# A change to a kernel

A Trainium2 kernel in raw Bass. Each change is traced through the code before it is run; then its result is given, and at the end why.

## The inputs

From the reference program:

~~~python
kernel_name = 'mk_xattn_ffn_d4_seqx_r8_79cab8'
~~~

The reference program's inputs, by name, type and shape:

~~~text
x: float32 [2, 512, 128]
ctx_1024: float32 [2, 77, 128]
mask_Bx1x1xS2_ik0: int32 [2, 1, 1, 77]
mask_1x1xSxS2_fk0: float32 [1, 1, 512, 77]
mask_Bx1xS2_ik1: int32 [2, 1, 77]
L0_xattn_fc_w: float32 [128, 128]
L0_xattn_fc_b: float32 [128]
L0_ffn_W1: float32 [512, 128]
L0_ffn_b1: float32 [512]
L0_ffn_W2: float32 [128, 512]
L0_ffn_b2: float32 [128]
L1_xattn_Wq: float32 [128, 1024]
L1_xattn_bq: float32 [1024]
L1_xattn_Wk: float32 [128, 1024]
L1_xattn_bk: float32 [1024]
L1_xattn_Wv: float32 [128, 1024]
L1_xattn_bv: float32 [1024]
L1_xattn_Wo: float32 [1024, 128]
L1_xattn_bo: float32 [128]
L1_ffn_gate_w: float32 [512, 128]
L1_ffn_up_w: float32 [512, 128]
L1_ffn_down_w: float32 [128, 512]
L1_ffn_s_in: float32 [1]
L1_ffn_s_in_down: float32 [1]
L2_xattn_Wq: float32 [128, 128]
L2_xattn_bq: float32 [128]
L2_xattn_Wk: float32 [128, 128]
L2_xattn_bk: float32 [128]
L2_xattn_Wv: float32 [128, 128]
L2_xattn_bv: float32 [128]
L2_xattn_Wp: float32 [128, 128]
L2_xattn_bp: float32 [128]
L2_ffn_ln1_w: float32 [4, 128]
L2_ffn_ln2_w: float32 [4, 128]
L2_ffn_wq: float32 [4, 128, 1024]
L2_ffn_wk: float32 [4, 128, 256]
L2_ffn_wv: float32 [4, 128, 256]
L2_ffn_wo: float32 [4, 1024, 128]
L2_ffn_wr: float32 [4, 128, 8]
L2_ffn_wg: float32 [4, 8, 128, 256]
L2_ffn_wu: float32 [4, 8, 128, 256]
L2_ffn_wd: float32 [4, 8, 256, 128]
L3_ffn_gate_w: float32 [8, 128]
L3_ffn_w1: float32 [8, 512, 128]
L3_ffn_w2: float32 [8, 128, 512]
L3_ffn_w3: float32 [8, 512, 128]
~~~

## The kernel

This version passes the check below. Parts that the changes do not touch are left out, as marked.

~~~python
from contextlib import ExitStack
import numpy as np
import concourse.bass as bass
# ... lines 4 to 9 stand in the diff
ACT = mybir.ActivationFunctionType
AX = mybir.AxisListType
P = 128
NB, S = 2, 512
TPH = S // P
NT = NB * TPH
SC = 77
NH = 16
HK = NH * SC
NCH = -(-HK // P)
LASTCH = HK - (NCH - 1) * P
HPB = 6
L = 4
NG = 4
HD = 64
NE = 8
# ... lines 26 to 29 left out
BLOCK = 16
STOP = 8
# ... lines 32 to 48 stand in the diff
        spread = sb("spread", [SC, NH, SC])
        half_power = sb("half_power", [P, TPH])
        rope = sb("rope", [P, 4, S])
        expert_id = sb("expert_id", [P, NT, NE])
        expert_id_i = sb("expert_id_i", [P, NT, NE], I32)
# ... lines 54 to 84 left out
        xnT = sb("xnT", [P, NT * P])
# ... lines 86 to 90 left out
        keyB = sb("keyB", [P, NB, NH, SC])
        valB = sb("valB", [P, NCH, NB, P])
        probs = sb("probs", [P, 2, HK])
# ... lines 94 to 96 left out
        big = sb("big", [P, NH * 512])
        probsT = big[:, 0:NCH * 512].rearrange("p (c n) -> p c n", c=NCH)
        qbig = sb("qbig", [P, 8, NB * S])
        ohead = sb("ohead", [P, 8, S])
# ... lines 101 to 115 left out
        nvt = big[:, 0:3 * 1536].rearrange("p (i n) -> p i n", i=3)
        levels = qbig[:, 4:8, :].rearrange("p a n -> p (a n)").bitcast(BF16).rearrange("p (i n) -> p i n", n=512)
        wq_bf, wT_bf = levels[:, 0:3, :], levels[:, 3:6, :]
        xqT_bf, hq_bf, hqT_bf, xq_bf = levels[:, 6:8, :], levels[:, 8:10, :], levels[:, 10:12, :], levels[:, 12, :]
        sgate, hid = ohead[:, 0:2, :], ohead[:, 2:4, :]
# ... lines 121 to 141 stand in the diff
        top_i = sb("top_i", [P, NT, NE], U32)
        top_f = sb("top_f", [P, NT, 2])
        rt = sb("rt", [P, 4, NT])
        hot = sb("hot", [P, 4, NT, NE])
        hbits = sb("hbits", [P, NT, NE])
        hbits2 = sb("hbits2", [P, 2, NT, NE])
        comb = sb("comb", [P, NE, NT])
        ld_x, ld_c, ld_0, ld_f, ld_1, ld_n, ld_2, ld_3 = (
            sem(n) for n in ("ld_x", "ld_ctx", "ld_l0", "ld_ffn0", "ld_l1", "ld_nvfp4", "ld_l2", "ld_misc"))
        consts_pool = sem("consts_pool")
        consts_dve = sem("consts_dve")
        link_d, link_p, sq_summed = sem("link_dve"), sem("link_pool"), sem("squares_summed")
        ln_stats, ln_rstd, xn_ready = sem("ln_stats"), sem("ln_rstd"), sem("xn_ready")
        tp_full, xnT_ready = sem("tp_full"), sem("xnT_ready")
        biased, x_updated = sem("biased"), sem("x_updated")
        y_full = sem("block_out_full")
        prep_full, prep_free = sem("prep_full"), sem("prep_free")
        s_full, s_free, sub_done, exp_done = sem("scores_full"), sem("scores_free"), sem("shifted"), sem("exp_done")
        rec_done, pn_done, tr_full, pT_ready = sem("rec_done"), sem("probs_normed"), sem("probsT_full"), sem("probsT_ready")
        av_full, oT_ready = sem("av_full"), sem("oT_ready")
        q_full, q_ready = sem("q_full"), sem("q_ready")
        h_full, h_ready = sem("h_full"), sem("h_ready")
        w_sums, gamma_full, gamma_ready = sem("weight_sums"), sem("gamma_full"), sem("gamma_ready")
        keys_cleared = sem("keys_cleared")
        tr1_full, pT1_ready, av1_full, oT1_ready = (sem(n) for n in ("probs1T_full", "probs1T_ready", "values1_full", "out1_ready"))
        wmax_ready, gmax_ready, wq_ready, wT_full, wT_ready = (sem(n) for n in ("wmax_ready", "gmax_ready", "wq_ready", "wT_full", "wT_ready"))
        xq_ready, xqT_full, xqT_ready = sem("xq_ready"), sem("xqT_full"), sem("xqT_ready")
        gu_full, silu_done, hid_done, hq_ready, hqT_full, hqT_ready = (sem(n) for n in ("gate_up_full", "silu_done", "hid_done", "hq_ready", "hqT_full", "hqT_ready"))
        ld_aw, ld_wo = sem("ld_attn_w"), sem("ld_wo")
        ld_mw = [sem(f"ld_expert_w_slot{k}") for k in range(2)]
# ... lines 172 to 180 stand in the diff
        sc3_full, sc3_shift, exp3, pn3, tr3, pT3_ready = (sem(n) for n in ("sc3_full", "sc3_shift", "exp3", "pn3", "tr3_full", "pT3_ready"))
        stored = sem("stored")
# ... lines 183 to 191 left out
        def tok(n):
            return slice(n * P, (n + 1) * P)
        def three_banks(n_banks):
# ... lines 195 to 200 stand in the diff
            sp.dma_start(x[:, :, :], a["x"].rearrange("b (t p) d -> p (b t) d", p=P)).then_inc(ld_x, 16)
            sp.dma_start(ctxT[:, :, :], a["ctxT"]).then_inc(ld_c, 16)
# ... lines 203 to 221 left out
            sp.dma_start(rope[:, :, :], a["rope"]).then_inc(ld_3, 16)
            sp.dma_start(ln_w[:, :, :], a["ln_w"]).then_inc(ld_3, 16)
            sp.dma_start(router[:, :, :], a["router"]).then_inc(ld_3, 16)
            sp.dma_start(router3[:, :], a["router3"]).then_inc(ld_3, 16)
            sp.dma_start(mask3_i[:, :, :], a["mask3"].partition_broadcast(P)).then_inc(ld_3, 16)
# ... lines 227 to 248 stand in the diff
            sp.wait_ge(stored, 16)
        @block.gpsimd
        def _(pool):
            link = Link(pool, link_p)
            link(pool.memset(ident[:, :], 0.0))
# ... lines 254 to 259 stand in the diff
                                    fill=0.0, base=0, pattern=[[-8, NH]], channel_multiplier=1))
            link(pool.affine_select(out=head_of_feature[:, :], in_=head_of_feature[:, :], compare_op=ALU.is_ge,
# ... lines 262 to 268 left out
            link(pool.memset(causal_bf[:, :], 0.0))
            pool.affine_select(out=causal_bf[:, :], in_=causal_bf[:, :], compare_op=ALU.is_ge, fill=-1e9,
# ... lines 271 to 278 stand in the diff
                cols = slice(TPH * h, TPH * (h + 1))
                link(pool.tensor_scalar(var_eps[:, cols], mean_var[:, cols, 1], EPS, None, ALU.add))
                pool.tensor_tensor(rstd[:, cols], var_eps[:, cols], half_power[:, :], ALU.pow).then_inc(ln_rstd, 1)
            def add_bias(k, n, h):
# ... lines 283 to 286 left out
                pool.tensor_tensor(half(xb, h), half(x, h),
                                   bias_row[:, n, :].unsqueeze(1).broadcast_to([P, TPH, P]),
                                   ALU.add).then_inc(biased, 1)
            def norm_probs(u):
                pool.wait_ge(rec_done, u + 1)
                pr = probs[:, u % 2, :].rearrange("p (h k) -> p h k", k=SC)
                pool.tensor_tensor(pr, pr, rowrec[:, u % 2, :].unsqueeze(2).broadcast_to([P, NH, SC]),
                                   ALU.mult).then_inc(pn_done, 1)
# ... lines 295 to 303 left out
            if STOP > 1:
                for h in range(NB):
                    add_bias(2 + h, 1, h)
                    if STOP > 2:
                        if h == 0:
                            pool.wait_ge(s_full, NT)
                            pool.memset(keyB[:, :, :, :], 0.0).then_inc(keys_cleared, 1)
# ... lines 311 to 318 left out
            if STOP > 3:
                pool.wait_ge(wmax_ready, 1)
                pool.partition_all_reduce(gmax[:, :], wmax[:, :], P, bass.bass_isa.ReduceOp.max).then_inc(gmax_ready, 1)
# ... lines 322 to 335 left out
            def gather_experts(m, base):
                for k in range(2):
                    for h in range(NB):
                        pool.wait_ge(m["weighted"], (base + k) * 2 + h + 1)
# ... lines 340 to 362 stand in the diff
                        gather_experts(moe2, l * NE + ee * 2)
            if STOP > 6:
                for h in range(NB):
                    rsqrt(13 + h, h, link)
            if STOP > 7:
                for h in range(NB):
                    rsqrt(15 + h, h, link)
                with pool.Fori(0, NE // 2) as ee:
                    gather_experts(moe3, ee * 2)
        @block.tensor
        def _(pe):
# ... lines 374 to 380 left out
            def spread_values(src, n):
                flat = spread[:, :, :].rearrange("k h j -> k (h j)")
                for c in range(NCH):
                    rows = P if c < NCH - 1 else LASTCH
# ... lines 385 to 396 left out
            def turn_probs(u, n):
# ... lines 398 to 400 left out
                for c in range(NCH):
                    rows = P if c < NCH - 1 else LASTCH
# ... lines 403 to 405 left out
            def attend(h, u0, n0, k, w):
# ... lines 407 to 414 left out
                for c in range(NCH):
                    rows = P if c < NCH - 1 else LASTCH
# ... lines 417 to 606 left out
            def rms_features(n, h):
                pe.wait_ge(rms_xn, n + 1)
                if h == 1:
                    pe.wait_ge(rms_xT, n)
# ... lines 611 to 617 left out
            def experts(m, ld, pair, nc_, cols, hbuf):
                F = nc_ * P
                for k in range(2):
                    w = stream[:, k * cols:(k + 1) * cols]
                    ex = pair * 2 + k
                    pe.wait_ge(ld[k], pair * 16 + 16)
                    for h in range(NB):
                        for c in range(nc_):
                            i = nc_ * h + c
                            if i >= 2:
                                pe.wait_ge(m["h_mul"], ex * (2 * nc_) + i - 1)
                            pe.matmul(bank[i % 2], w[:, c * P:(c + 1) * P], xnT[:, h * S:(h + 1) * S],
                                      start=True, stop=True)
                            pe.matmul(bank[3 + i % 2], w[:, F + c * P:F + (c + 1) * P], xnT[:, h * S:(h + 1) * S],
                                      start=True, stop=True).then_inc(m["up_full"], 1)
                    for h in range(NB):
                        pe.wait_ge(m["h_mul"], ex * (2 * nc_) + nc_ * (h + 1))
                        for t in range(TPH):
                            for c in range(nc_):
                                mm = pe.matmul(bank[5 + h][:, tok(t)], hbuf[:, h, c, tok(t)],
# ... lines 638 to 704 stand in the diff
                    for h in range(NB):
                        for t in range(TPH):
                            for j in range(8):
                                mm = pe.matmul(bank[h][:, tok(t)], oT2[:, j, h * S + t * P:h * S + (t + 1) * P],
                                               wo_sb[:, j, :], start=(j == 0), stop=(j == 7))
                        mm.then_inc(ao_full, 1)
                    for h in range(NB):
                        rms_features(l * 4 + 2 + h, h)
                    pe.wait_ge(rms_xT, l * 4 + 4)
# ... lines 714 to 743 left out
        def _(act):
            def features_out(k, h):
                act.wait_ge(tp_full, k)
                nc.scalar.copy(xnT[:, h * S:(h + 1) * S], bank[7]).then_inc(xnT_ready, 1)
# ... lines 748 to 770 left out
            if STOP > 1:
                act.wait_ge(ld_f, 48)
                for h in range(NB):
                    features_out(3 + h, h)
                    for c in range(4):
                        act.wait_ge(h_full, 4 * h + c + 1)
                        nc.scalar.activation(dense_h[:, h, c, :], bank[c], ACT.Relu,
                                             bias=b1c[:, c:c + 1]).then_inc(h_ready, 1)
            if STOP > 2:
# ... lines 780 to 782 left out
                def query_out(h, j, b):
                    act.wait_ge(q_full, 8 * h + j + 1)
                    nc.scalar.activation(qbig[:, j, h * S:(h + 1) * S], bank[b], ACT.Identity,
                                         bias=l1bqk[:, 0, j:j + 1]).then_inc(q_ready, 1)
                for j in range(8):
                    query_out(0, j, 3 + j % 4)
                for h in range(NB):
# ... lines 790 to 802 left out
                    for j in range(8):
                        act.wait_ge(av1_full, 8 * h + j + 1)
                        nc.scalar.copy(ohead[:, j, :], bank[5 + j % 2]).then_inc(oT1_ready, 1)
            if STOP > 3:
                for m in range(3):
                    act.wait_ge(wT_full, m + 1)
                    nc.scalar.copy(wT_bf[:, m, :], bank[m].bitcast(BF16)[:, 0:512]).then_inc(wT_ready, 1)
                def input_out(h):
                    act.wait_ge(xqT_full, h + 1)
                    nc.scalar.copy(xqT_bf[:, h, :], bank[7].bitcast(BF16)[:, 0:512]).then_inc(xqT_ready, 1)
                input_out(0)
                for n in range(NT + 1):
# ... lines 815 to 822 left out
                    if n >= 1:
                        act.wait_ge(hqT_full, n)
                        nc.scalar.copy(hqT_bf[:, (n - 1) % 2, :], bank[4].bitcast(BF16)[:, 0:512]).then_inc(hqT_ready, 1)
            if STOP > 4:
                for h in range(NB):
                    features_out(7 + h, h)
                for h in range(NB):
                    act.wait_ge(q_full, 17 + h)
                    nc.scalar.activation(qbig[:, 0, h * S:(h + 1) * S], bank[h], ACT.Identity,
                                         bias=l2bqk[:, 0:1]).then_inc(q_ready, 1)
                for h in range(NB):
                    attend(h, 2 * NT + TPH * h, NT + TPH * h, 8.0 ** -0.5)
            def rms_out(l, which, h):
                n = l * 4 + 2 * which + h
                act.wait_ge(rms_tp, n + 1)
                nc.scalar.activation(xnT[:, h * S:(h + 1) * S], bank[7], ACT.Copy,
                                     scale=ln_now[:, which:which + 1]).then_inc(rms_xT, 1)
            def experts(m, base, nc_):
                for k in range(2):
                    for i in range(2 * nc_):
                        n = (base + k) * (2 * nc_) + i
                        act.wait_ge(m["up_full"], n + 1)
# ... lines 845 to 879 stand in the diff
                    nc.scalar.activation(rt[:, 1, :], rt[:, 0, :], ACT.Exp).then_inc(top_exp, 1)
                    with act.Fori(0, NE // 2) as ee:
                        experts(moe2, l * NE + ee * 2, 2)
            if STOP > 6:
                for h in range(NB):
                    features_out(9 + h, h)
                for h in range(NB):
                    act.wait_ge(sc3_shift, h + 1)
                    nc.scalar.activation(probs[:, h, 0:TPH * SC], probs[:, h, 0:TPH * SC], ACT.Exp).then_inc(exp3, 1)
                for h in range(NB):
                    act.wait_ge(tr3, h + 1)
                    nc.scalar.copy(probs1T[:, h, :], bank[3 + h][0:SC, :]).then_inc(pT3_ready, 1)
            if STOP > 7:
                for h in range(NB):
                    features_out(11 + h, h)
                act.wait_ge(top_gap, L + 1)
                nc.scalar.activation(hot[:, 0:2, :, :], hot[:, 0:2, :, :], ACT.Exp).then_inc(top_exp, 1)
# ... lines 897 to 899 left out
        def _(dve):
# ... lines 901 to 915 left out
            def place_values(n):
                for c in range(NCH):
                    rows = P if c < NCH - 1 else LASTCH
# ... lines 919 to 1036 left out
            if STOP > 2:
# ... lines 1038 to 1040 left out
                for n in range(12):
                    dve.wait_ge(prep_full, P1 + n + 1)
                    if n < 8:
                        for e in range(2):
                            rows = slice(64 * e, 64 * e + 64)
# ... lines 1046 to 1137 left out
            def rms_half(n, h):
                for t in range(TPH * h, TPH * (h + 1)):
                    ins = nc.vector.scalar_tensor_tensor(xn[:, t, :], y[:, t, :], 1.0, y[:, t, :], ALU.mult, ALU.mult,
                                                         accum_out=sq_sum[:, t:t + 1])
# ... lines 1142 to 1144 left out
                nc.vector.tensor_scalar(var_eps[:, cols], sq_sum[:, cols], 1.0 / P, EPS, ALU.mult,
                                        ALU.add).then_inc(sq_ready, 1)
# ... lines 1147 to 1150 left out
            def add_clipped(n, h, src):
                nc.vector.tensor_tensor(half(y, h), half(y, h), src, ALU.add).then_inc(y_sum, 1)
# ... lines 1153 to 1158 left out
            def top_two(link, gap_sem=None):
# ... lines 1160 to 1165 left out
                if gap_sem is not None:
# ... lines 1167 to 1171 left out
            def blend(w1, w2, link):
                link(nc.vector.tensor_tensor(hot[:, 2, :, :], hot[:, 2, :, :], w1.unsqueeze(2).broadcast_to([P, NT, NE]), ALU.mult))
                link(nc.vector.tensor_tensor(hot[:, 3, :, :], hot[:, 3, :, :], w2.unsqueeze(2).broadcast_to([P, NT, NE]), ALU.mult))
                return nc.vector.tensor_tensor(comb[:, :, :].rearrange("p e t -> p t e"), hot[:, 2, :, :],
                                               hot[:, 3, :, :], ALU.add)
            def experts(m, base, e0, nc_, hbuf):
                for k in range(2):
                    for i in range(2 * nc_):
                        n = (base + k) * (2 * nc_) + i
                        dve.wait_ge(m["silu"], n + 1)
                        nc.vector.tensor_tensor(hbuf[:, i // nc_, i % nc_, :], bank[3 + i % 2], sil[:, i % 2, :],
                                                ALU.mult).then_inc(m["h_mul"], 1)
# ... lines 1184 to 1195 stand in the diff
                dve.wait_ge(xn_ready, 12)
                with dve.Fori(0, L) as l:
# ... lines 1198 to 1234 stand in the diff
                        rms_half(l * 4 + 2 + h, h)
                    rlink = Link(dve, link_r, l * ROUTER_LINKS)
# ... lines 1237 to 1241 left out
                    rlink(nc.vector.tensor_scalar(rt[:, 2, :], rt[:, 1, :], 1.0, None, ALU.add))
                    rlink(nc.vector.reciprocal(rt[:, 2, :], rt[:, 2, :]))
                    rlink(nc.vector.tensor_tensor(rt[:, 3, :], rt[:, 2, :], rt[:, 1, :], ALU.mult))
                    blend(rt[:, 2, :], rt[:, 3, :], rlink).then_inc(link_r, 1)
                    assert rlink.n + 1 == ROUTER_LINKS, rlink.n
                    with dve.Fori(0, NE // 2) as ee:
# ... lines 1248 to 1254 stand in the diff
                    dve.wait_ge(x_updated, 11 + h)
                    if STOP > 6:
                        norm_half(13 + h, h, x)
            if STOP > 6:
                link(nc.vector.tensor_scalar(keep3[:, :, :], mask3_i[:, :, :], 0.0, None, ALU.not_equal))
                link(nc.vector.tensor_scalar(fill3[:, :, :], keep3[:, :, :], 1e10, -1e10, ALU.mult, ALU.add))
                DROP = 0.1 / (P * 256)
                for h in range(NB):
# ... lines 1263 to 1269 left out
                    nc.vector.tensor_tensor(pr, pr, rowmax[:, h, 0:TPH].unsqueeze(2).broadcast_to([P, TPH, SC]),
                                            ALU.subtract).then_inc(sc3_shift, 1)
                for h in range(NB):
# ... lines 1273 to 1277 left out
                    nc.vector.tensor_tensor(pr, pr, rowrec[:, h, 0:TPH].unsqueeze(2).broadcast_to([P, TPH, SC]),
                                            ALU.mult).then_inc(pn3, 1)
# ... lines 1280 to 1283 left out
            if STOP > 7:
                dve.wait_ge(lg_full, L + 1)
# ... lines 1286 to 1300 left out
                nc.vector.tensor_tensor(keep[:, 1, :, :], keep[:, 1, :, :], g1, ALU.subtract).then_inc(top_gap, 1)
                dve.wait_ge(top_gap, L + 1)
                dve.wait_ge(top_exp, L + 1)
                link(nc.vector.tensor_tensor(hot[:, 0:2, :, :].rearrange("p i t e -> p i (t e)"),
                                             hot[:, 0:2, :, :].rearrange("p i t e -> p i (t e)"),
                                             keep[:, :, :, :].rearrange("p i t e -> p i (t e)"), ALU.mult))
                link(nc.vector.tensor_reduce(rt[:, 0:2, :], hot[:, 0:2, :, :], AX.X, ALU.add))
                link(nc.vector.reciprocal(rt[:, 2:4, :], rt[:, 0:2, :]))
                link(blend(rt[:, 2, :], rt[:, 3, :], link))
# ... lines 1310 to 1316 stand in the diff
    a["x"] = v["x"]
    c = v["ctx_1024"]
# ... lines 1319 to 1347 left out
    def swapped(w):
# ... lines 1349 to 1371 left out
~~~

## The check

Each version is built for the chip and then run in the instruction-level simulator with its race detector on. The run must end, and the outputs must be finite and agree with the reference within bounds. A version can fail by a data race, a semaphore race, a deadlock, NaN or inf, wrong values, a read of memory that it has not written, or a refusal by the build. The simulator fills memory that was never written with NaN and refuses most reads of bytes that still belong to an earlier tile.

## Change 1, to the kernel above

~~~diff
--- before.py
+++ after.py
@@ -4,6 +4,7 @@
 from concourse import mybir
 F32 = mybir.dt.float32
 BF16 = mybir.dt.bfloat16
+F16 = mybir.dt.float16
 U32 = mybir.dt.uint32
 I32 = mybir.dt.int32
 ALU = mybir.AluOpType
@@ -32,17 +33,21 @@
 AW = dict(q=0, qs=256, k=512, ks=640, v=768)
 AW_COLS = 832
 UNITS = NB * 2 * TPH * 2
+AHEAD = 3
+SLOTS = 4
+ITEMS = 13
 def transformer_program(nc, a, out):
     with ExitStack() as ctx:
         def sb(name, shape, dt=F32):
             return ctx.enter_context(nc.sbuf_tensor(name, shape, dt))
         def sem(name):
             return ctx.enter_context(nc.semaphore(name))
-        bank = [ctx.enter_context(nc.psum_tensor(f"bank{i}", [P, 512], F32)) for i in range(5)]
-        scores3 = ctx.enter_context(nc.psum_tensor("scores3", [P, 3, 512], F32))
-        bank = [scores3[:, 0, :], scores3[:, 1, :], scores3[:, 2, :]] + [b[:, :] for b in bank]
+        psum = ctx.enter_context(nc.psum_tensor("psum", [P, 8, 512], F32))
+        scores3 = psum[:, 0:3, :]
+        bank = [psum[:, i, :] for i in range(8)]
         ident = sb("ident", [P, P])
         ident_bf = sb("ident_bf", [P, P], BF16)
+        ident_h = sb("ident_h", [P, P], F16)
         causal_bf = sb("causal_bf", [P, P], BF16)
         head_of_feature = sb("head_of_feature", [P, NH])
         head_of_pair = sb("head_of_pair", [P, NCH, NH])
@@ -121,21 +126,24 @@
         aw = wide[:, 0, 0:AW_COLS]
         wo_sb = wide[:, 1, :].rearrange("p (j n) -> p j n", j=8)
         stream = wide[:, 2:5, :].rearrange("p a n -> p (a n)")
-        qT, kT = qbig[:, 0:2, :], qbig[:, 2, :]
-        rope_c = qbig[:, 3, :].rearrange("p (i n) -> p i n", i=2)
-        rope_s = qbig[:, 4, :].rearrange("p (i n) -> p i n", i=2)
-        vG = qbig[:, 5, 0:NT * HD].rearrange("p (t d) -> p t d", t=NT)
-        acc = qbig[:, 6, :].rearrange("p (t d) -> p t d", t=NT)
-        pbuf, pTs = ohead[:, 0:4, :], ohead[:, 4:6, :]
+        qT, kT = qbig[:, 0:4, :].rearrange("p (i j) n -> p i j n", i=2), qbig[:, 4:6, :]
+        vG = qbig[:, 6, :].rearrange("p (i t d) -> p i t d", i=2, t=NT)
+        acc = qbig[:, 7, :].rearrange("p (t d) -> p t d", t=NT)
+        rope_c, rope_s = (keyB[:, i, :, :].rearrange("p h k -> p (h k)")[:, 0:2 * S].rearrange("p (i n) -> p i n", i=2)
+                          for i in range(2))
+        pbuf = ohead[:, 0:SLOTS, :]
+        p_high = ohead[:, 4:6, :].rearrange("p a n -> p (a n)").bitcast(F16).rearrange("p (i n) -> p i n", i=SLOTS)
+        p_low = ohead[:, 6:8, :].rearrange("p a n -> p (a n)").bitcast(F16).rearrange("p (i n) -> p i n", i=SLOTS)
+        pT = probs[:, :, 0:2 * S].rearrange("p i (e n) -> p i e n", e=2)
         oT2 = big[:, :].rearrange("p (j n) -> p j n", j=8)
         sil = ohead[:, 0:2, :]
         hmo2 = ohead[:, 2:6, :].rearrange("p (h c) n -> p h c n", h=2)
         hmo3 = big[:, 0:4096].rearrange("p (h c n) -> p h c n", h=2, c=4)
         weighted = ohead[:, 6:8, :]
-        negmax = sb("negmax", [P, 4])
-        psums = sb("psums", [P, 4])
-        precs = sb("precs", [P, 4])
-        squares = sb("squares", [P, P])
+        negmax = sb("negmax", [P, AHEAD])
+        psums = sb("psums", [P, SLOTS])
+        precs = sb("precs", [P, SLOTS])
+        free = sb("free", [P, 6])
         sq_sum = sb("sq_sum", [P, NT])
         logits = sb("logits", [P, NT, NE])
         top = sb("top", [P, NT, NE])
@@ -172,9 +180,9 @@
         ld_mw3 = [sem(f"ld_expert3_w_slot{k}") for k in range(2)]
         sq_ready, rms_rstd, rms_xn, rms_tp, rms_xT = (sem(n) for n in ("squares_ready", "rms_rstd", "rms_xn", "rms_tp", "rms_xT"))
         y_sum, y_ready = sem("y_sum"), sem("y_ready")
-        v_full, v_ready, rp_full, rp_read, rope_out = (sem(n) for n in ("v_full", "v_ready", "rope_full", "rope_read", "rope_out"))
-        s2_full, max_done, exp2_done, rec2_done, pn2_done = (sem(n) for n in ("s2_full", "max_done", "exp2_done", "rec2_done", "pn2_done"))
-        tr2_full, pt_act, pt_dve, o2_full, o2_ready, ao_full = (sem(n) for n in ("tr2_full", "pt_by_act", "pt_by_dve", "o2_full", "o2_ready", "attn_out_full"))
+        item_full, item_read, rope_out = (sem(n) for n in ("item_full", "item_read", "rope_out"))
+        s2_full, max_done, exp2_done, rec2_done, high_done, low_done = (sem(n) for n in ("s2_full", "max_done", "exp2_done", "rec2_done", "high_done", "low_done"))
+        tr2_full, pT2_ready, o2_full, o2_ready, ao_full = (sem(n) for n in ("tr2_full", "pT2_ready", "o2_full", "o2_ready", "attn_out_full"))
         lg_full, top_gap, top_exp, link_r = sem("logits_full"), sem("top_gap"), sem("top_exp"), sem("link_router")
         moe2 = {n: sem(n + "2") for n in ("up_full", "silu", "h_mul", "down_full", "weighted", "acc_done")}
         moe3 = {n: sem(n + "3") for n in ("up_full", "silu", "h_mul", "down_full", "weighted", "acc_done")}
@@ -195,6 +203,13 @@
             if n_banks == 2:
                 return scores3[:, 0:2, 0:HPB * SC].rearrange("p b (h k) -> p b h k", k=SC)
             return scores3[:, 2, 0:4 * SC].rearrange("p (h k) -> p h k", k=SC)
+        QUERY_TILES = (3, 0, 2, 1)
+        def unit(j):
+            return j // 16, (j // 8) % 2, QUERY_TILES[(j // 2) % TPH], j % 2
+        def keys_of(j):
+            return P * (unit(j)[2] + 1)
+        def item_at(j):
+            return (j - 3) // 2 if j >= 3 and j % 2 and (j - 3) // 2 < ITEMS else None
         block = ctx.enter_context(nc.Block())
         @block.sync
         def _(sp):
@@ -227,22 +242,21 @@
             if STOP > 5:
                 sp.wait_ge(x_updated, 6)
                 with sp.Fori(0, L) as l:
-                    sp.wait_ge(ao_full, l * 2)
                     sp.dma_start(wo_sb, a["wo"][l]).then_inc(ld_wo, 16)
                     with sp.Fori(0, NG) as g:
-                        sp.wait_ge(rp_full, (l * NG + g) * 6)
+                        sp.wait_ge(item_full, (l * NG + g) * ITEMS + 1)
                         sp.dma_start(aw, a["attn_w"][l * NG + g]).then_inc(ld_aw, 16)
                     with sp.Fori(0, NE // 2) as ee:
                         for k in range(2):
                             ex = l * NE + ee * 2 + k
-                            sp.wait_ge(moe2["acc_done"], ex * 2)
+                            sp.wait_ge(moe2["acc_done"], ex * 2 + 1)
                             sp.dma_start(stream[:, k * 768:(k + 1) * 768], a["expert_w"][ex]).then_inc(ld_mw[k], 16)
             if STOP > 7:
-                sp.wait_ge(moe2["acc_done"], 2 + 2 * L * NE)
+                sp.wait_ge(moe2["acc_done"], 3 + 2 * L * NE)
                 with sp.Fori(0, NE // 2) as ee:
                     for k in range(2):
                         ex = ee * 2 + k
-                        sp.wait_ge(moe3["acc_done"], ex * 2)
+                        sp.wait_ge(moe3["acc_done"], ex * 2 + 1)
                         sp.dma_start(stream[:, k * 1536:(k + 1) * 1536], a["expert3_w"][ex]).then_inc(ld_mw3[k], 16)
             sp.wait_ge(x_updated, 2 * STOP)
             sp.dma_start(out.rearrange("b (t p) d -> p (b t) d", p=P), x[:, :, :]).then_inc(stored, 16)
@@ -254,6 +268,7 @@
             link(pool.affine_select(out=ident[:, :], in_=ident[:, :], compare_op=ALU.not_equal, fill=1.0,
                                     base=0, pattern=[[-1, P]], channel_multiplier=1))
             pool.tensor_copy(ident_bf[:, :], ident[:, :])
+            pool.tensor_copy(ident_h[:, :], ident[:, :])
             pool.tensor_copy(spread[:, :, :], ident[0:SC, 0:SC].unsqueeze(1).broadcast_to([SC, NH, SC]))
             link(pool.memset(head_of_feature[:, :], 1.0))
             link(pool.affine_select(out=head_of_feature[:, :], in_=head_of_feature[:, :], compare_op=ALU.is_ge,
@@ -271,8 +286,9 @@
                                base=0, pattern=[[-1, P]], channel_multiplier=1)
             link(pool.iota(expert_id_i[:, :, :], [[0, NT], [1, NE]], base=0, channel_multiplier=0))
             pool.tensor_copy(expert_id[:, :, :], expert_id_i[:, :, :])
-            pool.memset(squares[:, 0:2], 0.0).then_inc(moe2["acc_done"], 2)
-            pool.memset(squares[:, 2:4], 0.0).then_inc(moe3["acc_done"], 2)
+            pool.memset(free[:, 0:2], 0.0).then_inc(moe2["acc_done"], 3)
+            pool.memset(free[:, 2:4], 0.0).then_inc(moe3["acc_done"], 3)
+            pool.memset(free[:, 4:6], 0.0).then_inc(item_full, 1)
             pool.memset(half_power[:, :], -0.5).then_inc(consts_pool, 1)
             def rsqrt(k, h, link):
                 pool.wait_ge(ln_stats, k)
@@ -340,23 +356,30 @@
                         pool.tensor_tensor(half(acc, h), half(acc, h),
                                            weighted[:, h, :].rearrange("p (t d) -> p t d", t=TPH), ALU.add)\
                             .then_inc(m["acc_done"], 1)
+            def rotate(n, parity, i):
+                if i == 0 or i % 2:
+                    return
+                st = i // 2 - 1
+                pool.wait_ge(item_read, n * ITEMS + i + 1)
+                dst = kT[:, parity, :] if st < 2 else qT[:, parity, (st - 2) // 2, :]
+                pool.tensor_tensor(dst[:, (st % 2) * S:(st % 2 + 1) * S], rope_c[:, st % 2, :],
+                                   rope_s[:, st % 2, :], ALU.add).then_inc(rope_out, 1)
             if STOP > 5:
                 with pool.Fori(0, L) as l:
                     for h in range(NB):
                         rms_rsqrt(l * 4 + h, h, link)
-                    with pool.Fori(0, NG) as g:
+                    for i in range(ITEMS):
+                        rotate(l * NG, 0, i)
+                    for g in range(NG):
                         it = l * NG + g
-                        for st in range(6):
-                            pool.wait_ge(rp_read, it * 6 + st + 1)
-                            dst = kT if st < 2 else qT[:, (st - 2) // 2, :]
-                            pool.tensor_tensor(dst[:, (st % 2) * S:(st % 2 + 1) * S], rope_c[:, st % 2, :],
-                                               rope_s[:, st % 2, :], ALU.add).then_inc(rope_out, 1)
                         for j in range(UNITS):
-                            n = P * ((j // 2) % TPH + 1)
+                            n = keys_of(j)
                             pool.wait_ge(rec2_done, it * UNITS + j + 1)
-                            pool.tensor_tensor(pbuf[:, j % 4, 0:n], pbuf[:, j % 4, 0:n],
-                                               precs[:, j % 4:j % 4 + 1].broadcast_to([P, n]), ALU.mult)\
-                                .then_inc(pn2_done, 1)
+                            pool.tensor_tensor(p_high[:, j % SLOTS, 0:n], pbuf[:, j % SLOTS, 0:n],
+                                               precs[:, j % SLOTS:j % SLOTS + 1].broadcast_to([P, n]), ALU.mult)\
+                                .then_inc(high_done, 1)
+                            if g + 1 < NG and item_at(j) is not None:
+                                rotate(it + 1, (g + 1) % 2, item_at(j))
                     for h in range(NB):
                         rms_rsqrt(l * 4 + 2 + h, h, link)
                     with pool.Fori(0, NE // 2) as ee:
@@ -638,67 +661,76 @@
                                                w[:, 2 * F + c * P:2 * F + (c + 1) * P],
                                                start=(c == 0), stop=(c == nc_ - 1))
                         mm.then_inc(m["down_full"], 1)
-            def unit(j):
-                return j // 16, (j // 8) % 2, (j // 2) % TPH, j % 2
+            def project(n, i, b, n_banks):
+                if i == 0:
+                    pe.wait_ge(ld_aw, n * 16 + 16)
+                if i >= n_banks or n_banks == 1:
+                    pe.wait_ge(item_read, n * ITEMS + i - n_banks + 1)
+                if i == 0:
+                    for t in range(NT):
+                        mm = pe.matmul(bank[b][:, t * HD:(t + 1) * HD], xnT[:, tok(t)], aw[:, AW["v"]:AW["v"] + HD],
+                                       start=True, stop=True)
+                else:
+                    st, swapped = divmod(i - 1, 2)
+                    h = st % 2
+                    o = AW["ks" if swapped else "k"] if st < 2 else AW["qs" if swapped else "q"] + (st - 2) // 2 * P
+                    mm = pe.matmul(bank[b], aw[:, o:o + P], xnT[:, h * S:(h + 1) * S], start=True, stop=True)
+                mm.then_inc(item_full, 1)
             if STOP > 5:
                 pe.wait_ge(ld_3, 80)
                 with pe.Fori(0, L) as l:
                     for h in range(NB):
                         rms_features(l * 4 + h, h)
-                    with pe.Fori(0, NG) as g:
+                    pe.wait_ge(rms_xT, l * 4 + 2)
+                    for i in range(ITEMS):
+                        project(l * NG, i, i % 4, 4)
+                    for g in range(NG):
                         it = l * NG + g
-                        pe.wait_ge(rms_xT, l * 4 + 2)
-                        pe.wait_ge(ld_aw, it * 16 + 16)
-                        pe.wait_ge(exp2_done, it * UNITS)
-                        for n in range(NT):
-                            mm = pe.matmul(bank[0][:, n * HD:(n + 1) * HD], xnT[:, tok(n)], aw[:, AW["v"]:AW["v"] + HD],
-                                           start=True, stop=True)
-                        mm.then_inc(v_full, 1)
-                        for st in range(6):
-                            h, o = st % 2, (AW["k"] if st < 2 else AW["q"] + (st - 2) // 2 * P)
-                            os_ = AW["ks"] if st < 2 else AW["qs"] + (st - 2) // 2 * P
-                            if st >= 2:
-                                pe.wait_ge(rp_read, it * 6 + st - 1)
-                            pe.matmul(bank[1 + 2 * h], aw[:, o:o + P], xnT[:, h * S:(h + 1) * S], start=True, stop=True)
-                            pe.matmul(bank[2 + 2 * h], aw[:, os_:os_ + P], xnT[:, h * S:(h + 1) * S],
-                                      start=True, stop=True).then_inc(rp_full, 1)
-                        pe.wait_ge(v_ready, it + 1)
+                        q_now, k_now, v_now = qT[:, g % 2], kT[:, g % 2], vG[:, g % 2]
+                        pe.wait_ge(item_read, (it + 1) * ITEMS)
                         pe.wait_ge(rope_out, it * 6 + 6)
                         def scores(j):
                             b, p, qt, e = unit(j)
                             n = P * (qt + 1)
                             rows = slice(64 * e, 64 * e + 64)
-                            if j >= 3:
-                                pe.wait_ge(exp2_done, it * UNITS + j - 2)
-                            pe.matmul(bank[j % 3][:, 0:n], qT[rows, p, b * S + qt * P:b * S + (qt + 1) * P],
-                                      kT[rows, b * S:b * S + n], start=True, stop=False)
-                            pe.matmul(bank[j % 3][:, n - P:n], ident_bf[:, :], causal_bf[:, :],
+                            if j >= AHEAD:
+                                pe.wait_ge(exp2_done, it * UNITS + j - AHEAD + 1)
+                            pe.matmul(bank[j % AHEAD][:, 0:n], q_now[rows, p, b * S + qt * P:b * S + (qt + 1) * P],
+                                      k_now[rows, b * S:b * S + n], start=True, stop=False)
+                            pe.matmul(bank[j % AHEAD][:, n - P:n], ident_bf[:, :], causal_bf[:, :],
                                       start=False, stop=True).then_inc(s2_full, 1)
                         def turn(j):
                             b, p, qt, e = unit(j)
-                            pe.wait_ge(pn2_done, it * UNITS + j + 1)
+                            pe.wait_ge(low_done, it * UNITS + j + 1)
+                            if j >= 2:
+                                pe.wait_ge(pT2_ready, it * UNITS + j - 1)
                             for kb in range(qt + 1):
-                                mm = pe.transpose(bank[3 + j % 2][:, tok(kb)], pbuf[:, j % 4, tok(kb)], ident[:, :])
+                                for part in (p_high, p_low):
+                                    mm = pe.matmul(bank[4 + e][:, tok(kb)], part[:, j % SLOTS, tok(kb)], ident_h[:, :],
+                                                   start=(part is p_high), stop=(part is p_low))
                             mm.then_inc(tr2_full, 1)
-                        def values(j):
-                            b, p, qt, e = unit(j)
-                            pe.wait_ge(pt_dve if j % 2 else pt_act, it * (UNITS // 2) + j // 2 + 1)
-                            if j % 8 == 0 and j >= 16:
-                                pe.wait_ge(o2_ready, it * 4 + j // 8 - 1)
+                        def values(m):
+                            b, p, qt, _ = unit(2 * m)
+                            pe.wait_ge(pT2_ready, it * UNITS + 2 * m + 2)
+                            if m % 4 == 0 and m >= 8:
+                                pe.wait_ge(o2_ready, it * 4 + m // 4 - 1)
                             for kb in range(qt + 1):
-                                mm = pe.matmul(bank[5 + p][64 * e:64 * e + 64, tok(qt)], vG[:, TPH * b + kb, :],
-                                               pTs[:, j % 2, tok(kb)], start=(kb == 0), stop=(kb == qt))
-                            if j % 8 == 7:
+                                for e in range(2):
+                                    mm = pe.matmul(bank[6 + p][64 * e:64 * e + 64, tok(qt)], v_now[:, TPH * b + kb, :],
+                                                   pT[:, m % 2, e, tok(kb)], start=(kb == 0), stop=(kb == qt))
+                            if m % 4 == 3:
                                 mm.then_inc(o2_full, 1)
-                        for j in range(3):
+                        for j in range(AHEAD):
                             scores(j)
-                        for j in range(UNITS + 1):
-                            if j + 3 < UNITS:
-                                scores(j + 3)
-                            if j < UNITS:
-                                turn(j)
-                            if j >= 1:
-                                values(j - 1)
+                        for j in range(UNITS):
+                            if j + AHEAD < UNITS:
+                                scores(j + AHEAD)
+                            turn(j)
+                            if j % 2 == 1 and j >= 3:
+                                values(j // 2 - 1)
+                            if g + 1 < NG and item_at(j) is not None:
+                                project(it + 1, item_at(j), 3, 1)
+                        values(UNITS // 2 - 1)
                     pe.wait_ge(ld_wo, l * 16 + 16)
                     pe.wait_ge(exp2_done, (l + 1) * (NG * UNITS))
                     pe.wait_ge(o2_ready, (l + 1) * (NG * 4))
@@ -845,35 +877,39 @@
                         if i >= 2:
                             act.wait_ge(m["h_mul"], n - 1)
                         nc.scalar.activation(sil[:, i % 2, :], bank[i % 2], ACT.Silu).then_inc(m["silu"], 1)
+            def values_in(n, parity, b):
+                act.wait_ge(item_full, n * ITEMS + 2)
+                nc.scalar.copy(vG[:, parity].rearrange("p t d -> p (t d)"), bank[b]).then_inc(item_read, 1)
             if STOP > 5:
                 act.wait_ge(ld_3, 80)
                 with act.Fori(0, L) as l:
                     for h in range(NB):
                         rms_out(l, 0, h)
-                    with act.Fori(0, NG) as g:
+                    values_in(l * NG, 0, 0)
+                    for g in range(NG):
                         it = l * NG + g
-                        act.wait_ge(v_full, it + 1)
-                        nc.scalar.copy(qbig[:, 5, 0:NT * HD], bank[0]).then_inc(v_ready, 1)
                         def exp_unit(j):
-                            n = P * ((j // 2) % TPH + 1)
+                            n = keys_of(j)
                             act.wait_ge(max_done, it * UNITS + j + 1)
-                            nc.scalar.activation(pbuf[:, j % 4, 0:n], bank[j % 3][:, 0:n], ACT.Exp,
-                                                 bias=negmax[:, j % 4:j % 4 + 1],
-                                                 accum_out=psums[:, j % 4:j % 4 + 1]).then_inc(exp2_done, 1)
-                        for j in range(3):
+                            nc.scalar.activation(pbuf[:, j % SLOTS, 0:n], bank[j % AHEAD][:, 0:n], ACT.Exp,
+                                                 bias=negmax[:, j % AHEAD:j % AHEAD + 1],
+                                                 accum_out=psums[:, j % SLOTS:j % SLOTS + 1]).then_inc(exp2_done, 1)
+                        for j in range(AHEAD):
                             exp_unit(j)
-                        for j in range(UNITS + 1):
-                            if j + 3 < UNITS:
-                                exp_unit(j + 3)
-                            if j < UNITS and j % 2 == 0:
-                                n = P * ((j // 2) % TPH + 1)
-                                act.wait_ge(tr2_full, it * UNITS + j + 1)
-                                nc.scalar.copy(pTs[:, 0, 0:n], bank[3][:, 0:n]).then_inc(pt_act, 1)
-                            if j >= 1 and j % 8 == 0:
-                                i = j // 8 - 1
-                                act.wait_ge(o2_full, it * 4 + i + 1)
-                                pair = big[:, bass.ds((g * 2 + i % 2) * (NB * S) + (i // 2) * S, S)]
-                                nc.scalar.copy(pair, bank[5 + i % 2]).then_inc(o2_ready, 1)
+                        def out_ready(i):
+                            act.wait_ge(o2_full, it * 4 + i + 1)
+                            nc.scalar.copy(oT2[:, g * 2 + i % 2, (i // 2) * S:(i // 2 + 1) * S], bank[6 + i % 2]).then_inc(o2_ready, 1)
+                        for j in range(UNITS):
+                            if j + AHEAD < UNITS:
+                                exp_unit(j + AHEAD)
+                            n = keys_of(j)
+                            act.wait_ge(tr2_full, it * UNITS + j + 1)
+                            nc.scalar.copy(pT[:, (j // 2) % 2, j % 2, 0:n], bank[4 + j % 2][:, 0:n]).then_inc(pT2_ready, 1)
+                            if g + 1 < NG and item_at(j) == 0:
+                                values_in(it + 1, (g + 1) % 2, 3)
+                            if j % 8 == 2 and j > 8:
+                                out_ready(j // 8 - 1)
+                        out_ready(3)
                     for h in range(NB):
                         rms_out(l, 1, h)
                     act.wait_ge(top_gap, l + 1)
@@ -1184,12 +1220,19 @@
                     for h in range(NB):
                         n = (base + k) * 2 + h
                         dve.wait_ge(m["down_full"], n + 1)
-                        dve.wait_ge(m["acc_done"], n + 1)
+                        dve.wait_ge(m["acc_done"], n + 2)
                         w = comb[:, bass.ds(e0 + k, 1), TPH * h:TPH * (h + 1)].rearrange("p e t -> p (e t)")
                         nc.vector.tensor_tensor(weighted[:, h, :].rearrange("p (t d) -> p t d", t=TPH),
                                                 bank[5 + h].rearrange("p (t d) -> p t d", t=TPH),
                                                 w.unsqueeze(2).broadcast_to([P, TPH, P]), ALU.mult)\
                             .then_inc(m["weighted"], 1)
+            def rope_product(n, i, b):
+                st, swapped = divmod(i - 1, 2)
+                dve.wait_ge(item_full, n * ITEMS + i + 2)
+                if st >= 2:
+                    dve.wait_ge(rope_out, n * 6 + st - 1)
+                nc.vector.tensor_tensor((rope_s if swapped else rope_c)[:, st % 2, :], bank[b],
+                                        rope[:, (2 if st < 2 else 0) + swapped, :], ALU.mult).then_inc(item_read, 1)
             ROUTER_LINKS = 10
             if STOP > 5:
                 dve.wait_ge(ld_3, 80)
@@ -1198,37 +1241,38 @@
                     nc.vector.tensor_copy(ln_now[:, :], ln_w[:, :, bass.ds(l, 1)].rearrange("p w l -> p (w l)"))
                     for h in range(NB):
                         rms_half(l * 4 + h, h)
-                    with dve.Fori(0, NG) as g:
+                    for i in range(1, ITEMS):
+                        rope_product(l * NG, i, i % 4)
+                    for g in range(NG):
                         it = l * NG + g
-                        for st in range(6):
-                            i = 2 if st < 2 else 0
-                            b = 1 + 2 * (st % 2)
-                            dve.wait_ge(rp_full, it * 6 + st + 1)
-                            if st >= 2:
-                                dve.wait_ge(rope_out, it * 6 + st - 1)
-                            nc.vector.tensor_tensor(rope_c[:, st % 2, :], bank[b], rope[:, i, :], ALU.mult)
-                            nc.vector.tensor_tensor(rope_s[:, st % 2, :], bank[b + 1], rope[:, i + 1, :],
-                                                    ALU.mult).then_inc(rp_read, 1)
                         def row_max(j):
-                            n = P * ((j // 2) % TPH + 1)
+                            n = keys_of(j)
                             dve.wait_ge(s2_full, it * UNITS + j + 1)
-                            nc.vector.tensor_reduce(negmax[:, j % 4:j % 4 + 1], bank[j % 3][:, 0:n], AX.X, ALU.max,
+                            nc.vector.tensor_reduce(negmax[:, j % AHEAD:j % AHEAD + 1], bank[j % AHEAD][:, 0:n], AX.X, ALU.max,
                                                     negate=True).then_inc(max_done, 1)
                         def row_rec(j):
                             dve.wait_ge(exp2_done, it * UNITS + j + 1)
-                            nc.vector.reciprocal(precs[:, j % 4:j % 4 + 1], psums[:, j % 4:j % 4 + 1]).then_inc(rec2_done, 1)
-                        for j in range(3):
+                            nc.vector.reciprocal(precs[:, j % SLOTS:j % SLOTS + 1], psums[:, j % SLOTS:j % SLOTS + 1]).then_inc(rec2_done, 1)
+                        def low_part(j):
+                            n = keys_of(j)
+                            dve.wait_ge(high_done, it * UNITS + j + 1)
+                            nc.vector.scalar_tensor_tensor(p_low[:, j % SLOTS, 0:n], pbuf[:, j % SLOTS, 0:n],
+                                                           precs[:, j % SLOTS:j % SLOTS + 1], p_high[:, j % SLOTS, 0:n],
+                                                           ALU.mult, ALU.subtract).then_inc(low_done, 1)
+                        for j in range(AHEAD):
                             row_max(j)
                         row_rec(0)
+                        row_rec(1)
+                        low_part(0)
                         for j in range(UNITS):
-                            if j + 3 < UNITS:
-                                row_max(j + 3)
+                            if j + AHEAD < UNITS:
+                                row_max(j + AHEAD)
+                            if j + 2 < UNITS:
+                                row_rec(j + 2)
                             if j + 1 < UNITS:
-                                row_rec(j + 1)
-                            if j % 2 == 1:
-                                n = P * ((j // 2) % TPH + 1)
-                                dve.wait_ge(tr2_full, it * UNITS + j + 1)
-                                nc.vector.tensor_copy(pTs[:, 1, 0:n], bank[4][:, 0:n]).then_inc(pt_dve, 1)
+                                low_part(j + 1)
+                            if g + 1 < NG and item_at(j):
+                                rope_product(it + 1, item_at(j), 3)
                     for h in range(NB):
                         dve.wait_ge(ao_full, l * 2 + h + 1)
                         add_clipped(l * 4 + h, h, bank[h].rearrange("p (t d) -> p t d", t=TPH))
@@ -1248,7 +1292,7 @@
                         dve.wait_ge(link_r, (l + 1) * ROUTER_LINKS)
                         experts(moe2, l * NE + ee * 2, ee * 2, 2, hmo2)
                     for h in range(NB):
-                        dve.wait_ge(moe2["acc_done"], (l + 1) * (2 * NE) + 1 + h)
+                        dve.wait_ge(moe2["acc_done"], (l + 1) * (2 * NE) + 2 + h)
                         add_clipped(l * 4 + 2 + h, h, half(acc, h))
                 for h in range(NB):
                     nc.vector.tensor_tensor(half(x, h), half(x, h), half(y, h), ALU.add).then_inc(x_updated, 1)
@@ -1310,7 +1354,7 @@
                 with dve.Fori(0, NE // 2) as ee:
                     experts(moe3, ee * 2, ee * 2, 4, hmo3)
                 for h in range(NB):
-                    dve.wait_ge(moe3["acc_done"], 2 * NE + 1 + h)
+                    dve.wait_ge(moe3["acc_done"], 2 * NE + 2 + h)
                     nc.vector.tensor_tensor(half(x, h), half(x, h), half(acc, h), ALU.add).then_inc(x_updated, 1)
 def host_layout(v):
     a = {}
~~~

### Trace

1. Hunks in order.
   - The constants gain `F16`, `AHEAD=3`, `SLOTS=4` and `ITEMS=13`.
   - PSUM becomes one tensor `[P,8,512]`. `ident_h` is fp16.
   - The views of `qbig`, `ohead`, `keyB` and `probs` move. `free` replaces `squares`.
   - Semaphores: `item_full`/`item_read` replace `v_full`, `v_ready`, `rp_full` and `rp_read`. `high_done`/`low_done` replace `pn2_done`, and `pT2_ready` replaces `pt_act`/`pt_dve`.
   - SP: the `ao_full` wait goes, and the `aw` load waits on `item_full`. The `acc_done` waits move by 1.
   - Pool: new initial increments, `rotate`, and an fp16 `p_high` product.
   - PE: `project`, banks 0-3 in the prologue and bank 3 inside the units; turning by matmul in banks 4/5; values in banks 6/7.
   - ACT: `values_in`, and every copy into `pT`.
   - DVE: `rope_product`, `low_part`, and shifted `acc_done` waits.

2. Do the shapes close? `qT` is 4 rows of 1024, split 2x2. `kT` is rows 4-5. `vG` is 2*8*64 = 1024 in row 6, and `acc` is row 7. `rope_c` takes 1024 of the 16*77 = 1232 floats of `keyB[:, i]`. `p_high` is 2*512 floats = 2048 halves = 4*512. `pT` takes 1024 of 1232. PSUM is 8*2 KiB = 16 KiB, exactly the partition. All fit.

3. Does the removed `sp.wait_ge(ao_full, l * 2)` expose `wo_sb`? For l>=1, SP has already passed `moe2["acc_done"] >= ex * 2 + 1` for ex up to 8l-1. With 3 initial, that needs 16l-4 real increments, the last 12 of them from experts of layer l-1. Their PE matmuls follow the `wo_sb` matmuls, and the Trainium skill states that MATMULs start and complete in program order. Closed.

4. The `acc_done` offsets: initial 2 becomes 3, and the waits `ex*2`, `n+1` and `+1+h` become `ex*2+1`, `n+2` and `+2+h`. The number of real increments required is unchanged. Closed.

5. `item_full` starts at 1 by Pool, and PE adds 13 per group. SP waits for `(l*NG+g)*13 + 1`: 1 for the first load, 14 for the second. PE's first increment follows `ld_aw`, which follows SP's wait on Pool's increment, so the two sources are ordered. ACT waits for 2, and DVE's item 1 for 3. Each threshold is met by one known increment.

6. The unit pipeline at a middle trip, j=10.
   - ACT's `exp_unit(13)` writes `pbuf` slot 1, last used by unit 9. DVE issued `low_part(9)` in trip 8, before `row_max(13)` in trip 10, and ACT waits for that maximum. The DVE queue is strict FIFO, and the drain separates start times. `low_part(9)` itself waited for `high_done`, so Pool's read is covered.
   - `p_high` slot 10%4=2 was read by `turn(6)`. Pool waits for `row_rec(10)`, which DVE issued after `row_max(11)`, and `scores(11)` follows `turn(7)` on PE.
   - `negmax` slot 13%3=1 was read by exp 10, and `scores(13)` waits for `exp2_done` of 10.
   - `turn(10)` rewrites bank 4 after `pT2_ready` counts 9 copies, so copy 8 is done.
   - `pT[:, 1]` is rewritten by copy 10. `values(3)` read it in PE trip 9, ahead of `turn(10)`.

7. `values` keeps two accumulation groups open in bank 6+p, at partitions 0-63 and 64-127. Does one group's `start` clear the other? The Trainium skill puts the zero region at bank x written 32-partition quadrants and says that groups in different quadrants are independent. Closed. `turn` opens and finishes one column block at a time (high then low), which is also sound. Both fp16 operands, with an fp32 output in PSUM, match.

8. `item_read` has two incrementing engines. ACT: `nc.scalar.copy(vG[:, parity]..., bank[b]).then_inc(item_read, 1)` for item 0. DVE: `rope_product` ends with `.then_inc(item_read, 1)` for items 1-12. Which increment meets each wait?
   - Inside the units `n_banks == 1`. Project 1 waits for `n*13 + 1`, so ACT's increment must come before DVE's item 1 exists. Each later item waits likewise. Ordered.
   - In the prologue `project(l * NG, i, i % 4, 4)` issues items 0-3 into banks 0-3 with no `item_read` wait. At i=4 PE waits for `n*ITEMS + 4 - 4 + 1`, that is 1 for l=0, and then writes bank 0, which holds item 0, the values.

9. Does something order DVE's item 1 behind ACT's item 0? `rope_product(l*NG, 1, 1)` waits only for `item_full >= 3`, which PE reaches after projecting items 0 and 1. For `st < 2` there is no `rope_out` wait. ACT's `values_in` waits for `item_full >= 2`. No wait joins ACT's copy to DVE's product. `rms_xT` orders only the earlier ACT instructions `rms_out`, not this copy.
   So `item_read >= 1` can be met by DVE's product of item 1 while ACT still reads bank 0. PE would then write item 4 over the values. The Trainium skill says that engines run independently and meet only through semaphores, and that a TensorE write beside a ScalarE read of one bank is a collision.

10. Could likely timing hide it? ACT may start one projection earlier, so its increment probably arrives first in a run. That is no ordering: a race detector asks whether the threshold can be met by the other increment, and it can. For i=5 the threshold 2 is likewise reachable by DVE items 1 and 2. Pool's `rotate` at i=2 waits for 3, which ACT 0 + DVE 1,2 or DVE 1,2,3 can reach. Its data is safe either way, but the count is ambiguous as well. The replaced code kept `v_ready` and `rp_read` apart, one per engine.

11. Deadlock? Inside the units item i sits at j = 3+2i, the last at j=27. PE projects after `turn(j)`. DVE takes the product after `low_part(j+1)`, and ACT copies item 0 after its own copy 3. Pool's `rotate` follows the high part. DVE's `rope_out` wait at st>=2 is for a rotation two stages back, done in an earlier trip. `aw` for it+1 loads once all items of `it` are projected. No cycle appears.

12. Later readers of `keyB` and `probs` in omitted lines cannot be checked and carry no weight here.

13. Ranking. The first fault met is in the first layer's prologue: `pe.wait_ge(item_read, n * ITEMS + i - n_banks + 1)` at i=4, a shared semaphore incremented by two unordered engines. It is a semaphore race in itself. The data race on bank 0 is its consequence and comes after the wait. The forecast is a report of a semaphore race on `item_read`, with the bank 0 race as the less likely label.

Verdict before the run: it fails with a semaphore race (chance of passing: 6 in 100).

### Result

The version failed with a semaphore race.

~~~text
SemaphoreRace: DVE (I-7315) increments semaphore 173:item_read from 1 to 2 and is not ordered after PE (I-2154)'s wait for it >= 1, which can be met by Activation (I-5166) (incremented it to 1) and also by this update: on hardware the wait may pass after either.
~~~

## Trying a fix

Steps 8, 9 and 13 found it: on semaphore 173, `item_read`, PE's wait for >= 1 can be met by Activation's values copy or by DVE's unordered increment. The repair must order DVE's item 1 after that copy; in `rope_product`, one wait covers every group and later threshold.

~~~diff
--- before.py
+++ after.py
@@ -1230,4 +1230,6 @@
                 st, swapped = divmod(i - 1, 2)
                 dve.wait_ge(item_full, n * ITEMS + i + 2)
+                if i == 1:
+                    dve.wait_ge(item_read, n * ITEMS + 1)
                 if st >= 2:
                     dve.wait_ge(rope_out, n * 6 + st - 1)
~~~

Item 0's increment by ACT now precedes DVE's twelve, and PE's wait for `(it + 1) * ITEMS` precedes the next group's item 0. Every threshold then counts one fixed sequence. ACT's copy needs only `item_full`, so the prologue gains no cycle; inside the units ACT copies at j=3, before DVE's item 1 at j=5. The remaining risk is a later fault hidden by this early stop, perhaps in left-out lines that use `keyB` or `probs`. Chance of passing: 84 in 100.

The patched version deadlocked.

~~~text
DeadlockException: Deadlock detected!
simulate(): machine quiescent with 10 timeline(s) still parked — deadlock:
  Core 0: DVE waits for PL, PL waits for ACT, ACT waits for DVE.
  The program has branches, so an instruction said to be still to come may never run.
  Core 0: DVE is stuck at I-7473 (TensorScalarPtr, kernel.py:1261): high_done (Sem179) is 8 and must be >= 9. PL I-381 (TensorTensor, kernel.py:378) adds 1 on each pass of its loop, and PL is stuck in that loop at I-415; 127 more instructions would add to it.
  Core 0: PL is stuck at I-415 (TensorTensor, kernel.py:365): item_read (Sem173) is 15 and must be >= 16. ACT I-5166 (TensorCopy, kernel.py:882) adds 1 on each pass of its loop, and ACT is stuck in that loop at I-5238; 51 more instructions would add to it.
[cut]
~~~

### A second try, on top of the first

The first fault is gone: the semaphore race no longer shows, and a deadlock that it hid does. `high_done` is 8, so DVE's stop is `low_part(8)` in trip 7 of the first group, ahead of `rope_product` for item 2. Pool is in the same trip, after `p_high` 7, in `rotate` for item 2: `item_read` must reach 13 + 2 + 1 = 16 and is 15, items 0 and 1. The increment due is DVE's; the message names ACT because ACT shares the semaphore. Product 2 follows `low_part(8)`, which needs `p_high` 8, which follows that `rotate`. Step 11 missed this cycle; the change's `rotate` line made it, likewise for every even item after 0. The rotation must follow the next high part; moving it in Pool leaves DVE's order intact.

~~~diff
--- before.py
+++ after.py
@@ -379,6 +379,6 @@
                                                precs[:, j % SLOTS:j % SLOTS + 1].broadcast_to([P, n]), ALU.mult)\
                                 .then_inc(high_done, 1)
-                            if g + 1 < NG and item_at(j) is not None:
-                                rotate(it + 1, (g + 1) % 2, item_at(j))
+                            if g + 1 < NG and item_at(j - 1) is not None:
+                                rotate(it + 1, (g + 1) % 2, item_at(j - 1))
                     for h in range(NB):
                         rms_rsqrt(l * 4 + 2 + h, h, link)
~~~

Pool now rotates item 2 in trip 8, after `p_high` 8, so `low_part(8)` and product 2 can finish first. DVE's `low_part(9)` waits for that rotation only through `p_high` 9, and product 2 precedes it. Item 12 rotates in trip 28 of 32. The `rope_out` waits still find their rotations in earlier trips: item 5's product in trip 13 needs the one of trip 8. Values or left-out lines, not reached so far, remain the risk. Chance of passing: 82 in 100.

The patched version passed the check.

The run confirms both patches together; neither was run alone to a pass, and the patched version was not run on a chip. They cure both faults. The wait at `i == 1` gives up the overlap of DVE's first product with ACT's copy in the prologue. "The rotation must follow the next high part" is too strong: issuing `rope_product` before `low_part(j + 1)` would also break the cycle. "The repair must order DVE's item 1 after that copy" is too strong as well: separate semaphores for ACT's copy and DVE's products, as `v_ready` and `rp_read` were, would also end the race. Issuing `rope_product` before `low_part(j + 1)` was not run.

## Why change 1 failed

A wait for at least a count is safe from a further increment when that increment is ordered after the wait, or after the increments that the wait counted. Before the change `v_ready` and `rp_read` each had one incrementing engine.

The deadlock has a second rule: engines issue in program order, so a wait must not stand ahead of work that its partner needs before it can satisfy that wait. Before the change Pool's six rotations and DVE's products all stood ahead of the unit loops.

The race could give wrong values on a chip: if DVE finishes first, PE writes item 4 into bank 0 while ACT reads it, the collision of step 9. That order was not run.

The trace in hindsight. The forecast was right, decided by steps 8 and 9.

Step 11 is false: "No cycle appears." The second run met the cycle in layer 0 at g=0, j=7, once the race in the prologue was closed. None of the waits in it depends on timing, so every schedule that gets there stops. The patched version removes it with `item_at(j - 1)`.

To carry over. When several engines increment one semaphore, check for each threshold that every increment it does not count is ordered after the wait or after the increments it counts. When work is threaded into a pipeline, compare each engine's in-order position of waits with its partner's lookahead.
